# A change to a kernel

A Trainium2 kernel in Tile for eight cores. Each change is traced through the code before it is run; then its result is given, and at the end why.

## The inputs

From the reference program:

~~~python
kernel_name = 'mk_conv_preact_d2_conv_nchw192_1a3352'
~~~

The reference program's inputs, by name, type and shape, before any split over the cores:

~~~text
x: bfloat16 [32, 192, 56, 56]
L0_conv_W1: bfloat16 [256, 192]
L0_conv_b1: bfloat16 [256]
L0_conv_Wv: bfloat16 [256, 192]
L0_conv_bv: bfloat16 [256]
L0_conv_W2: bfloat16 [192, 256]
L0_conv_b2: bfloat16 [192]
L0_conv_alpha: bfloat16 [1]
L0_conv_beta: bfloat16 [1]
L1_conv_qkv_w: bfloat16 [576, 192]
L1_conv_qkv_b: bfloat16 [576]
L1_conv_proj_w: bfloat16 [192, 192]
L1_conv_proj_b: bfloat16 [192]
L1_conv_bias_table: bfloat16 [49, 6]
~~~

## The kernel

This version passes the check below. Parts that the changes do not touch are left out, as marked.

~~~python
import numpy as np
import concourse.bass as bass
import concourse.tile as tile
from concourse import mybir
F32 = mybir.dt.float32
BF = mybir.dt.bfloat16
AF = mybir.ActivationFunctionType
OP = mybir.AluOpType
AX = mybir.AxisListType
NI = 4
C = 192
HW = 56
PX = HW * HW
GROUPS = [list(range(8))]
def input_shard_spec():
    return {"x": (("core_a", "core_b", "hbm"), None, None, None)}
def yx(ap):
    return ap.rearrange("c (y x) -> c y x", x=HW)
class K:
    pass
def setup(k):
    nc, tc, ins = k.nc, k.tc, k.ins
    cp = k.const
    ps = k.ps0
    ident = cp.tile([128, 128], BF, name="ident")
    nc.gpsimd.memset(ident[:], 1.0)
    nc.gpsimd.affine_select(out=ident[:], in_=ident[:], pattern=[[-1, 128]], compare_op=OP.is_equal, fill=0.0, base=0, channel_multiplier=1)
    k.ident = ident
    G = cp.tile([96, 96], F32, name="G")
    nc.gpsimd.memset(G[:], 1.0 / 6)
    Gv = G[:].rearrange("p (g e) -> p g e", e=6)
    nc.gpsimd.affine_select(out=Gv, in_=Gv, pattern=[[-6, 16], [0, 6]], compare_op=OP.is_ge, fill=0.0, base=0, channel_multiplier=1)
    nc.gpsimd.affine_select(out=Gv, in_=Gv, pattern=[[6, 16], [0, 6]], compare_op=OP.is_ge, fill=0.0, base=5, channel_multiplier=-1)
    k.G = G
    hm = cp.tile([128, 2, 4, 8, 4], BF, name="hm")
    nc.gpsimd.memset(hm[:], 0.0)
    hs = cp.tile([128, 2, 8], BF, name="hs")
    nc.gpsimd.memset(hs[:], 0.0)
    BO = cp.tile([128, 128], F32, name="BO")
    nc.gpsimd.memset(BO[:], 0.0)
    for a in range(4):
        p = slice(32 * a, 32 * a + 32)
        nc.gpsimd.memset(BO[p, p], 1.0)
        for dt in range(2):
            nc.gpsimd.memset(hm[p, dt, :, 4 * dt + a, :], 1.0)
            nc.gpsimd.memset(hs[p, dt, 4 * dt + a:4 * dt + a + 1], 1.0)
    k.hm, k.hs, k.BO = hm, hs, BO
    ones = cp.tile([128, 32], BF, name="ones")
    nc.gpsimd.memset(ones[:], 1.0)
    k.ones = ones
    left = cp.tile([112, 4], F32, name="left")
    nc.gpsimd.memset(left[:], 1.0)
    nc.gpsimd.affine_select(out=left[:], in_=left[:], pattern=[[-28, 4]], compare_op=OP.is_ge, fill=0.0, base=0, channel_multiplier=1)
    nc.gpsimd.affine_select(out=left[:], in_=left[:], pattern=[[28, 4]], compare_op=OP.is_ge, fill=0.0, base=13, channel_multiplier=-1)
    lr = cp.tile([112, 2], F32, name="lr")
    nc.vector.tensor_reduce(out=lr[:, 0:1], in_=left[:], axis=AX.X, op=OP.add)
    nc.vector.tensor_scalar(out=lr[:, 1:2], in0=lr[:, 0:1], scalar1=-1.0, scalar2=1.0, op0=OP.mult, op1=OP.add)
    PI = cp.tile([112, 7, 4], BF, name="PI")
    nc.vector.memset(PI[:], 0.0)
    nc.vector.tensor_copy(out=PI[:, 0:4, 0:2], in_=lr[:].unsqueeze(1).broadcast_to([112, 4, 2]))
    nc.vector.tensor_copy(out=PI[:, 3:7, 2:4], in_=lr[:].unsqueeze(1).broadcast_to([112, 4, 2]))
    nc.gpsimd.affine_select(out=PI[:, 3, 0:2], in_=PI[:, 3, 0:2], pattern=[[0, 2]], compare_op=OP.is_ge, fill=0.0, base=55, channel_multiplier=-1)
    nc.gpsimd.affine_select(out=PI[:, 3, 2:4], in_=PI[:, 3, 2:4], pattern=[[0, 2]], compare_op=OP.is_ge, fill=0.0, base=-56, channel_multiplier=1)
    k.PI = cp.tile([112, 7, 8, 4], BF, name="PIh")
    nc.vector.tensor_copy(out=k.PI[:], in_=PI[:].unsqueeze(2).broadcast_to([112, 7, 8, 4]))
def setup_weights(k):
    nc, ins = k.nc, k.ins
    cp, ps, ident = k.const, k.ps0, k.ident
    def load_cast_col(name, dram_ap, shape):
        t = cp.tile(shape, BF, name=name + "_b")
        nc.sync.dma_start(out=t[:], in_=dram_ap)
        f = cp.tile(shape, F32, name=name)
        nc.vector.tensor_copy(out=f[:], in_=t[:])
        return f
    W1n = cp.tile([128, 2, 193], BF, name="W1n")
    nc.sync.dma_start(out=W1n[:, :, 0:192], in_=ins["L0_conv_W1"].rearrange("(t d) c -> d t c", t=2))
    with nc.allow_non_contiguous_dma(reason="bias columns"):
        nc.sync.dma_start(out=W1n[:, :, 192:193], in_=ins["L0_conv_b1"].rearrange("(t d o) -> d t o", t=2, o=1))
        k.b1 = load_cast_col("b1", ins["L0_conv_b1"].rearrange("(t d) -> d t", t=2), [128, 2])
        k.b2 = load_cast_col("b2", ins["L0_conv_b2"].rearrange("(t d) -> d t", t=2), [96, 2])
        qb = cp.tile([128, 4], BF, name="qkb_b")
        nc.gpsimd.memset(qb[:], 0.0)
        b = ins["L1_conv_qkv_b"]
        for o, s, w, c in ((0, 0, 128, 0), (0, 192, 128, 1), (0, 128, 64, 2), (64, 320, 64, 2)):
            nc.sync.dma_start(out=qb[o:o + w, c:c + 1], in_=b[s:s + w].rearrange("(d o) -> d o", o=1))
        k.qkb = cp.tile([128, 4], F32, name="qkb")
        nc.vector.tensor_copy(out=k.qkb[:], in_=qb[:])
        k.pb = load_cast_col("pb", ins["L1_conv_proj_b"].rearrange("(t d) -> d t", t=2), [96, 2])
        ab = cp.tile([112, 2], BF, name="ab_b")
        nc.sync.dma_start(out=ab[:, 0:1], in_=ins["L0_conv_alpha"].unsqueeze(0).broadcast_to([112, 1]))
        nc.sync.dma_start(out=ab[:, 1:2], in_=ins["L0_conv_beta"].unsqueeze(0).broadcast_to([112, 1]))
        k.nab = cp.tile([112, 2], F32, name="nab")
        nc.vector.tensor_scalar(out=k.nab[:], in0=ab[:], scalar1=-1.0, scalar2=None, op0=OP.mult)
    k.W1n = W1n
    wl = k.wload
    def transposed(name, src, n_out, n_in, step, dst_p, dst_t, brow=None):
        nt = n_out // step
        nat = wl.tile([step, nt, n_in], BF, name=name + "_n")
        nc.sync.dma_start(out=nat[:], in_=src.rearrange("(t d) c -> d t c", t=nt))
        rows = dst_p + (1 if brow is not None else 0)
        T = cp.tile([rows, dst_t, n_out], BF, name=name)
        for ct in range(dst_t):
            for t0 in range(0, nt, 4):
                n = min(4, nt - t0)
                pt = ps.tile([dst_p, 4, step], BF, name="tp", tag="m")
                for t in range(n):
                    nc.tensor.transpose(pt[:, t, :], nat[:, t0 + t, ct * dst_p:(ct + 1) * dst_p], ident[0:step, 0:step])
                nc.vector.tensor_copy(out=T[0:dst_p, ct, t0 * step:(t0 + n) * step], in_=pt[:, 0:n, :].rearrange("p a b -> p (a b)"))
        if brow is not None:
            nc.sync.dma_start(out=T[dst_p:dst_p + 1, dst_t - 1, :], in_=brow.unsqueeze(0))
        return T
    k.W1T = transposed("W1T", ins["L0_conv_W1"], 256, 192, 128, 96, 2, ins["L0_conv_b1"])
    k.WvT = transposed("WvT", ins["L0_conv_Wv"], 256, 192, 128, 96, 2, ins["L0_conv_bv"])
    k.W2T = transposed("W2T", ins["L0_conv_W2"], 192, 256, 96, 128, 2)
    k.qkvT = transposed("qkvT", ins["L1_conv_qkv_w"], 576, 192, 96, 96, 2, ins["L1_conv_qkv_b"])
    k.wC = cp.tile([96, 2, 128], BF, name="wC")
    nc.vector.tensor_copy(out=k.wC[:, :, 0:64], in_=k.qkvT[0:96, :, 128:192])
    nc.vector.tensor_copy(out=k.wC[:, :, 64:128], in_=k.qkvT[0:96, :, 320:384])
    pn = wl.tile([96, 2, 192], BF, name="pw_n")
    nc.sync.dma_start(out=pn[:], in_=ins["L1_conv_proj_w"].rearrange("(t d) c -> d t c", t=2))
    k.pT = cp.tile([128, 2, 192], BF, name="pT")
    nc.vector.memset(k.pT[:], 0.0)
    for c, w in ((0, 128), (1, 64)):
        pt = ps.tile([128, 2, 96], BF, name="tp", tag="m")
        for t in range(2):
            nc.tensor.transpose(pt[0:w, t, :], pn[:, t, 128 * c:128 * c + w], ident[0:96, 0:96])
        nc.vector.tensor_copy(out=k.pT[0:w, c, :], in_=pt[0:w].rearrange("p a b -> p (a b)"))
WIDE = 22
LV = 32
UROW = 14 * LV
CLS = [(4, 18), (1, 20), (1, 20), (0, 18)]
QX0 = [0, 11, 25, 38]
def setup_mask(k):
    nc, ins = k.nc, k.ins
    cp, wl = k.const, k.wload
    Tn = wl.tile([6, 49], BF, name="Tn")
    with nc.allow_non_contiguous_dma(reason="bias table"):
        nc.sync.dma_start(out=Tn[:], in_=ins["L1_conv_bias_table"].rearrange("i h -> h i"))
    Te = wl.tile([6, 49], F32, name="Te")
    nc.scalar.activation(out=Te[:], in_=Tn[:], func=AF.Exp)
    B = wl.tile([6, 21, 14, LV], BF, name="B")
    nc.gpsimd.memset(B[:], 0.0)
    for u in range(7):
        for v in range(7):
            i = (6 - u) * 7 + (6 - v)
            nc.gpsimd.tensor_copy(out=B[:, 7 + u, :, v], in_=Te[:, i:i + 1].broadcast_to([6, 14]))
    Z = wl.tile([1, LV], BF, name="Z")
    nc.gpsimd.memset(Z[:], 0.0)
    n = 6 * 21 * UROW
    D = k.dram.tile([LV + n], BF, name="Dmask")
    nc.sync.dma_start(out=D[0:LV].unsqueeze(0), in_=Z[:])
    nc.sync.dma_start(out=D[LV:LV + n].rearrange("(u h f) -> h u f", h=6, u=21), in_=B[:].rearrange("h u c v -> h u (c v)"))
    W = wl.tile([112, 14, 6, WIDE], BF, name="W")
    Dt = D[:]
    for a in range(8):
        off = LV + (7 - a) * 6 * UROW - 1
        src = bass.AP(Dt.tensor, Dt.offset + off, [[LV - 1, 14], [UROW, 84], [1, WIDE]])
        nc.sync.dma_start(out=W[14 * a:14 * a + 14].rearrange("p b h e -> p (b h) e"), in_=src)
    k.Mk = []
    for j in (0, 1, 3):
        e0, w = CLS[j]
        M = cp.tile([112, 6, 14, w], BF, name="Mk%d" % j)
        for h in range(6):
            if True:
                nc.gpsimd.tensor_copy(out=M[:, h], in_=W[:, :, h, e0:e0 + w])
        k.Mk.append(M)
    k.Mk = [k.Mk[0], k.Mk[1], k.Mk[1], k.Mk[2]]
def strip(s):
    return max(0, 8 * s - 3), min(HW, 8 * s + 5)
def krows(t):
    return max(0, 8 * t - 3), min(HW, 8 * t + 11)
def av_pieces(s):
    r0, r1 = strip(s)
    for t in (s - 1, s):
        if 0 <= t < 7:
            a, b = krows(t)
            a, b = max(a, r0), min(b, r1)
            for j in range(4):
                yield t, j, a, b
def setup_pad(k):
    nc = k.nc
    cp = k.const
    k.padr = {s: cp.tile([128, 2, strip(s)[1] - strip(s)[0], HW], BF, name="padr%d" % s) for s in (0, 7)}
    k.pade = cp.tile([128, 2, HW, 2, 3], BF, name="pade")
    tot = cp.tile([128, 2], F32, name="padtot")
    for ct in range(2):
        heads = [(32 * h, h) for h in range(4)] if ct == 0 else [(64, 4), (96, 5)]
        lo = 64 if ct else 0
        if ct:
            for s in (0, 7):
                nc.gpsimd.memset(k.padr[s][0:64, ct], 0.0)
            nc.gpsimd.memset(k.pade[0:64, ct], 0.0)
        for s in (3, 0, 1, 2, 4, 5, 6, 7):
            r0, r1 = strip(s)
            den = k.psd.tile([128, r1 - r0, HW], F32, name="dpad", tag="d")
            for g, h in heads:
                first = True
                for t, j, a, b in av_pieces(s):
                    w = CLS[j][1]
                    q = QX0[j]
                    o = 8 * t - 3
                    nc.tensor.matmul(den[g:g + 32, a - r0:b - r0, q:q + w], lhsT=k.ones[0:112, :],
                                     rhs=k.Mk[j][:, h, a - o:b - o, :], start=first, stop=True, skip_group_check=True)
                    first = False
            if s == 3:
                nc.vector.tensor_copy(out=tot[lo:, ct:ct + 1], in_=den[lo:, 4, 28:29])
            if s in (0, 7):
                nc.scalar.activation(out=k.padr[s][lo:, ct], in_=den[lo:], func=AF.Identity, scale=-1.0, bias=tot[lo:, ct:ct + 1])
            else:
                for e in range(2):
                    nc.scalar.activation(out=k.pade[lo:, ct, r0:r1, e, :], in_=den[lo:, :, 53 * e:53 * e + 3], func=AF.Identity, scale=-1.0, bias=tot[lo:, ct:ct + 1])
def group_norm(k, x, xn, order):
    nc, sm = k.nc, k.small
    st = sm.tile([96, 2, 7, 6], F32, name="gst")
    mv = sm.tile([96, 2, 2], F32, name="gmv")
    for ct in range(2):
        for q in range(7):
            nc.vector.bn_stats(out=st[:, ct, q, :], in_=x[:, ct, 448 * q:448 * q + 448])
            yield
        nc.vector.bn_aggr(out=mv[:, ct, :], in_=st[:, ct])
    me = sm.tile([96, 2, 2], F32, name="gme")
    nc.vector.tensor_mul(out=me[:, :, 1], in0=mv[:, :, 0], in1=mv[:, :, 0])
    nc.vector.tensor_add(out=me[:, :, 1], in0=me[:, :, 1], in1=mv[:, :, 1])
    nc.vector.tensor_copy(out=me[:, :, 0], in_=mv[:, :, 0])
    yield
    pg = k.b([96, 2, 2], F32, "pg")
    nc.tensor.matmul(pg[:].rearrange("p a b -> p (a b)"), lhsT=k.G[:], rhs=me[:].rearrange("p a b -> p (a b)"), start=True, stop=True)
    yield
    ge = sm.tile([96, 2, 2], F32, name="gge")
    nc.vector.tensor_copy(out=ge[:], in_=pg[:])
    va = sm.tile([96, 2], F32, name="gva")
    nc.vector.tensor_mul(out=va[:], in0=ge[:, :, 0], in1=ge[:, :, 0])
    nc.vector.tensor_sub(out=va[:], in0=ge[:, :, 1], in1=va[:])
    nc.vector.tensor_scalar(out=va[:], in0=va[:], scalar1=0.0, scalar2=1e-5, op0=OP.max, op1=OP.add)
    yield
    rs = sm.tile([96, 2], F32, name="grs")
    nc.scalar.activation(out=rs[:], in_=va[:], func=AF.Ln)
    nc.scalar.activation(out=rs[:], in_=rs[:], func=AF.Exp, scale=-0.5)
    yield
    nb = sm.tile([96, 2], F32, name="gnb")
    nc.vector.tensor_mul(out=nb[:], in0=ge[:, :, 0], in1=rs[:])
    nc.vector.tensor_scalar(out=nb[:], in0=nb[:], scalar1=-1.0, scalar2=None, op0=OP.mult)
    yield
    n = 0
    for ct in range(2):
        for dst, src in order(xn[0:96, ct, :], x[:, ct, :]):
            if k.starting and n % 2 == 0:
                nc.vector.tensor_scalar(out=dst, in0=src, scalar1=rs[:, ct:ct + 1], scalar2=nb[:, ct:ct + 1], op0=OP.mult, op1=OP.add)
            elif k.starting:
                nc.scalar.activation(out=dst, in_=src, func=AF.Identity, scale=rs[:, ct:ct + 1], bias=nb[:, ct:ct + 1])
            else:
                nc.gpsimd.tensor_scalar(out=dst, in0=src, scalar1=rs[:, ct:ct + 1], scalar2=nb[:, ct:ct + 1], op0=OP.mult, op1=OP.add)
            n += 1
            yield
def region_order(xn, x):
    v = xn.rearrange("c (j r y x) -> c j r y x", r=4, y=4, x=28)
    for r in range(4):
        ry, rx = r // 2, r % 2
        yield v[:, :, r], yx(x)[:, 28 * ry:28 * ry + 28, 28 * rx:28 * rx + 28].rearrange("c (j y) x -> c j y x", y=4)
def block_order(xn, x):
    v = xn.rearrange("c (t j y x) -> c t j y x", j=4, y=8, x=14)
    for j in range(4):
        yield v[:, :, j], x.rearrange("c (t y x) -> c t y x", y=8, x=HW)[:, :, :, 14 * j:14 * j + 14]
def load(k, i):
    x = k.xp.tile([96, 2, PX], BF, name="x")
    src = k.ins["x"][i].rearrange("(t c) h w -> c t (h w)", t=2)
    for ct in range(2):
        k.nc.sync.dma_start(out=x[:, ct, :], in_=src[:, ct, :])
    return x
def split_hi_lo(k, src, hi, lo):
    k.nc.vector.tensor_copy(out=hi, in_=src)
    k.nc.vector.tensor_sub(out=lo, in0=src, in1=hi)
def together(*gens):
    gens = list(gens)
    while gens:
        for g in list(gens):
            if next(g, gens) is gens:
                gens.remove(g)
            else:
                yield
def layer0(k, i, x, xn):
    nc, sm = k.nc, k.small
    yield from group_norm(k, x, xn, region_order)
    def chunk(ct, r, j):
        p = 97 if ct else 96
        return xn[0:p, ct, 448 * j + 112 * r:448 * j + 112 * r + 112]
# ... lines 287 to 289 left out
        pt = k.b([112, 4, 192], BF, "xtp")
# ... lines 291 to 299 left out
    def gather_T(lhs):
        o = k.b([128, 193], F32, "gT")
        for r in range(4):
            for j in range(7):
                nc.tensor.matmul(o[32 * r:32 * r + 32, :], lhsT=lhs(j, r), rhs=xT[:, j, r, 0:193], start=(j == 0), stop=(j == 6))
        return o
    def back(src, dst):
        o = k.b([97, 2, 128], BF, "bk")
        nc.tensor.transpose(o[0:96, 0, :], src[:, 0:96], k.ident[:])
        nc.tensor.transpose(o[0:97, 1, :], src[:, 96:193], k.ident[:])
        yield
        nc.vector.tensor_copy(out=dst[0:96, 0, :], in_=o[0:96, 0, :])
        nc.vector.tensor_copy(out=dst[0:97, 1, :], in_=o[0:97, 1, :])
        yield
    C2 = sm.tile([97, 2, 4, 2, 32], BF, name="C2")
    poolf = sm.tile([128, 193], F32, name="poolf")
    rn = sm.tile([112, 7, 4, 8], F32, name="rn")
    def proj_d(W, rhs, n, name):
        o = k.b([128, 2, n], F32, name)
        for dt in range(2):
            for ct in range(2):
                w = 97 if ct else 96
                nc.tensor.matmul(o[:, dt, :], lhsT=W[0:w, ct, 128 * dt:128 * dt + 128], rhs=rhs[0:w, ct, :], start=(ct == 0), stop=(ct == 1))
        return o
    def norms():
        for j in range(7):
            sq = k.sqp.tile([128, 2, 448], BF, name="sq")
# ... lines 327 to 339 left out
    def centers():
        pp = gather_T(lambda j, r: k.PI[:, j].rearrange("p h m -> p (h m)"))
        yield
        nc.vector.tensor_scalar(out=poolf[:], in0=pp[:], scalar1=1.0 / 196, scalar2=None, op0=OP.mult)
        poolb = sm.tile([128, 193], BF, name="poolb", tag="tb")
        nc.vector.tensor_copy(out=poolb[:], in_=poolf[:])
        yield
        poolh = sm.tile([97, 2, 128], BF, name="poolh", tag="th")
# ... lines 348 to 351 left out
        cqs = sm.tile([128, 2, 16], F32, name="cqs")
        nc.vector.tensor_copy(out=cqs[:], in_=cq[:])
        csq = sm.tile([128, 2, 16], F32, name="csq")
# ... lines 355 to 359 left out
        cr = sm.tile([128, 32], F32, name="cr")
# ... lines 361 to 365 left out
        cn = sm.tile([128, 2, 16], F32, name="cn")
        nc.vector.tensor_mul(out=cn[:].rearrange("p a b -> p (a b)"), in0=cqs[:].rearrange("p a b -> p (a b)"), in1=cr[:])
        cb = sm.tile([128, 2, 4, 8, 4], F32, name="cb")
# ... lines 369 to 372 left out
        ch = sm.tile([128, 2, 128], BF, name="ch", tag="c1")
        cl = sm.tile([128, 2, 128], BF, name="cl")
# ... lines 375 to 377 left out
        for ct in range(2):
# ... lines 379 to 385 left out
        for ct in range(2):
# ... lines 387 to 397 left out
    sg = k.simp.tile([112, 224, 4], F32, name="sg")
    for j0, j1 in ((0, 2), (2, 4), (4, 6), (6, 7)):
        S = k.b([112, j1 - j0, 4, 2, 32], F32, "S0")
        for j in range(j0, j1):
            for r in range(4):
                for ct in range(2):
                    w = 97 if ct else 96
                    nc.tensor.matmul(S[:, j - j0, r].rearrange("p a b -> p (a b)"), lhsT=chunk(ct, r, j), rhs=C2[0:w, ct, r].rearrange("p a b -> p (a b)"), start=(ct == 0), stop=(ct == 1))
            yield
        a, b = 32 * j0, 32 * j1
        v = sg[:, a:b, :]
        hi, lo = (S[:, :, :, u, :].rearrange("p j r f -> p (j r) f") for u in range(2))
        nc.scalar.copy(out=v.rearrange("p (a h) m -> p a (h m)", h=8), in_=hi)
        yield
        nc.vector.tensor_add(out=v.rearrange("p (a h) m -> p a (h m)", h=8), in0=v.rearrange("p (a h) m -> p a (h m)", h=8), in1=lo)
        nc.gpsimd.tensor_tensor(out=v, in0=v, in1=rn[:, a:b].unsqueeze(2).broadcast_to([112, b - a, 4]), op=OP.mult)
        yield
    sgf = sg[:].rearrange("p a m -> p (a m)")
    nc.scalar.activation(out=sgf, in_=sgf, func=AF.Exp, scale=k.nab[:, 0:1], bias=k.nab[:, 1:2])
    yield
    nc.vector.tensor_scalar(out=sgf, in0=sgf, scalar1=1e19, scalar2=1.0, op0=OP.min, op1=OP.add)
    yield
    nc.scalar.activation(out=sgf, in_=sgf, func=AF.Ln)
    nc.scalar.activation(out=sgf, in_=sgf, func=AF.Exp, scale=-1.0)
    yield
    mx = sm.tile([112, 224], F32, name="mx")
    nc.vector.tensor_reduce(out=mx[:], in_=sg[:], axis=AX.X, op=OP.max)
    yield
    eqt = k.simp.tile([128, 896], BF, name="eqt", tag="e")
    eq = eqt[0:112].rearrange("p (a m) -> p a m", m=4)
    nc.vector.tensor_tensor(out=eq, in0=sg[:], in1=mx[:].unsqueeze(2).broadcast_to([112, 224, 4]), op=OP.is_ge)
    yield
    mk = k.simp.tile([112, 224, 4], BF, name="mk")
    acc = sm.tile([112, 224], BF, name="acc")
# ... lines 432 to 439 left out
    sim = k.simp.tile([112, 7, 4, 32], BF, name="sim")
    nc.vector.tensor_mul(out=sim[:].rearrange("p j r f -> p (j r f)"), in0=sgf, in1=mk[:].rearrange("p a m -> p (a m)"))
    mkv = mk[:].rearrange("p (j rh) m -> p j (rh m)", j=7)
    yield
    pa = gather_T(lambda j, r: sim[:, j, r, :])
    yield
    agb = sm.tile([128, 193], BF, name="agb", tag="tb")
    nc.vector.tensor_add(out=agb[:], in0=pa[:], in1=poolf[:])
    yield
    ag = sm.tile([97, 2, 128], BF, name="ag", tag="th")
    yield from back(agb, ag)
    pn = k.b([128, 1], F32, "pn")
    for j in range(7):
        nc.tensor.matmul(pn[:], lhsT=mkv[:, j, :], rhs=k.ones[0:112, 0:1], start=(j == 0), stop=(j == 6))
    yield
    rc = sm.tile([128, 1], F32, name="rc")
    nc.vector.tensor_scalar(out=rc[:], in0=pn[:], scalar1=1.0, scalar2=None, op0=OP.add)
    nc.vector.reciprocal(out=rc[:], in_=rc[:])
    yield
    av = proj_d(k.WvT, ag, 128, "av")
    yield
    avm = sm.tile([128, 2, 128], BF, name="avm", tag="c1")
    nc.vector.tensor_mul(out=avm[:].rearrange("p a b -> p (a b)"), in0=av[:].rearrange("p a b -> p (a b)"), in1=k.hm[:].rearrange("p t r h m -> p (t r h m)"))
    yield
    pz = k.b([128, 192], F32, "pz")
    for dt in range(2):
        nc.tensor.matmul(pz[:], lhsT=avm[:, dt, :], rhs=k.W2T[:, dt, :], start=(dt == 0), stop=(dt == 1))
    yield
    for r in range(4):
        p = slice(32 * r, 32 * r + 32)
        nc.vector.tensor_scalar(out=k.Zr[p, r, :], in0=pz[p, :], scalar1=rc[p, 0:1], scalar2=None, op0=OP.mult)
    yield
    k.phase = "dve2"
    simt = k.simp.tile([128, 896], BF, name="simt", tag="e")
    simT = simt[:, 0:784].rearrange("p (j q) -> p j q", j=7)
    for j0, j1 in ((0, 4), (4, 7)):
        pt = k.b([128, j1 - j0, 112], BF, "smt")
        for j in range(j0, j1):
            nc.tensor.transpose(pt[:, j - j0, :], sim[:, j].rearrange("p r f -> p (r f)"), k.ident[0:112, 0:112])
        yield
        nc.vector.tensor_copy(out=simT[:, j0:j1], in_=pt[:])
        yield
    for ct in range(2):
        for r in range(4):
            ry, rx = r // 2, r % 2
            for j0, j1 in ((0, 4), (4, 7)):
                n = 4 * (j1 - j0)
                o = k.b([96, n, 28], F32, "o0")
                nc.tensor.matmul(o[:].rearrange("p a b -> p (a b)"), lhsT=k.Zr[:, r, 96 * ct:96 * ct + 96], rhs=simT[:, j0:j1].rearrange("p a b -> p (a b)"), start=True, stop=True)
                yield
                xv = yx(x[:, ct, :])[:, 28 * ry + 4 * j0:28 * ry + 4 * j0 + n, 28 * rx:28 * rx + 28]
                nc.vector.scalar_tensor_tensor(out=xv, in0=o[:], scalar=k.b2[:, ct:ct + 1], in1=xv, op0=OP.add, op1=OP.add)
                yield
def background(k):
    for i in range(NI):
        xn = k.xn[(2 * i) % 3]
        k.phase = "dve"
        yield from layer0(k, i, k.xs[i], xn)
        xn = k.xn[(2 * i + 1) % 3]
        yield from group_norm(k, k.xs[i], xn, block_order)
        k.ready = i + 1
        k.phase = ""
        yield
def on_act(k):
    k.turn += {"act": 0.1, "dve": 0.9, "dve2": 0.9, "": 0.5}[k.phase]
    if k.turn >= 1:
        k.turn -= 1
        return True
    return False
def qkv_uses(k, i, qk=(), v=()):
    nc = k.nc
    xn = k.xn[(2 * i + 1) % 3]
    def use(w, t, evs, raster=False):
        box = []
        def mm():
            o = k.f([128, 448], F32, "qkp")
            box.append(o)
            for ct in range(2):
                rhs = xn[0:96, ct, 448 * t:448 * t + 448]
                d = o[:]
                if raster:
                    rhs = rhs.rearrange("c (j y x) -> c y j x", j=4, x=14)
                    d = d.rearrange("c (y j x) -> c y j x", j=4, x=14)
                nc.tensor.matmul(d, lhsT=w(ct), rhs=rhs, start=(ct == 0), stop=(ct == 1))
        def ev():
            for e in evs:
                e(box[0])
        return mm, ev
    def act_bias(dst, p, c, shape=None):
        def e(o):
            src = o[p] if shape is None else shape(o[p])
            if on_act(k):
                nc.scalar.activation(out=dst, in_=src, func=AF.Identity, bias=k.qkb[p, c:c + 1])
            else:
                nc.vector.tensor_scalar(out=dst, in0=src, scalar1=k.qkb[p, c:c + 1], scalar2=None, op0=OP.add)
        return e
    vec_bias = act_bias
    full, lo, hi = slice(0, 128), slice(0, 64), slice(64, 128)
    def spread(kt, kz, heads, c):
        def e(o):
            for h in heads:
                g = 32 * (h % 4)
                s = g + (64 if c else 0)
                nc.sync.dma_start(out=kz[g:g + 32, h, :], in_=kt[s:s + 32, c, :])
        return e
    def q_c(t):
        dst = k.qC[lo, 448 * t:448 * t + 448].rearrange("c (y j x) -> c y j x", j=4, x=14)
        return act_bias(dst, lo, 2, lambda o: o.rearrange("c (j y x) -> c y j x", j=4, x=14))
    for t in qk:
        kt = k.kp.tile([128, 2, 448], BF, name="kt")
        kz = k.kz[k.nkz % 3]
        k.nkz += 1
        k.kt[i, t] = kz
        yield use(lambda ct: k.qkvT[0:96, ct, 192:320], t, [vec_bias(kt[:, 0, :], full, 1), spread(kt, kz, range(4), 0)])
        yield use(lambda ct: k.wC[:, ct, :], t, [q_c(t), vec_bias(kt[hi, 1, :], hi, 2), spread(kt, kz, (4, 5), 1)])
        yield use(lambda ct: k.qkvT[0:96, ct, 0:128], t, [act_bias(k.qA[:, 448 * t:448 * t + 448], full, 0)], True)
    for t in v:
        V = k.Vp.tile([112, 4, 192], BF, name="V")
        k.V[i, t] = V
        for j0 in (0, 2):
            box = []
            def mm(j0=j0, box=box):
                o = k.f([112, 2, 192], F32, "vp")
                box.append(o)
                for jj in range(2):
                    j = j0 + jj
                    for ct in range(2):
                        w = 97 if ct else 96
                        kb = xn[0:w, ct, 448 * t + 112 * j:448 * t + 112 * j + 112]
                        nc.tensor.matmul(o[:, jj, :], lhsT=kb, rhs=k.qkvT[0:w, ct, 384:576], start=(ct == 0), stop=(ct == 1))
            def ev(j0=j0, box=box, V=V):
                if not on_act(k):
                    nc.vector.tensor_copy(out=V[:, j0:j0 + 2, :], in_=box[0][:])
                else:
                    nc.scalar.copy(out=V[:, j0:j0 + 2, :], in_=box[0][:])
            yield mm, ev
SCALE = 32 ** -0.5
def av_steps(k, i, s, fq):
    nc = k.nc
    r0, r1 = strip(s)
    R = r1 - r0
    n = R * HW
    x = k.xs[i]
    st = {}
    pieces = list(av_pieces(s))
    flat = lambda t: t.rearrange("p a b -> p (a b)")
    def pads(dst, ct):
        if s in (0, 7):
            nc.tensor.matmul(flat(dst[:]), lhsT=k.ident[:], rhs=flat(k.padr[s][:, ct]), start=True, stop=True, skip_group_check=True)
        else:
            for e in range(2):
                nc.tensor.matmul(dst[:, :, 53 * e:53 * e + 3], lhsT=k.ident[:], rhs=k.pade[:, ct, r0:r1, e, :], start=(e == 0), stop=True, skip_group_check=True)
    def piece(m, half):
        t, j, a, b = pieces[m]
# ... lines 594 to 597 left out
        P = k.P[i, t, j]
        V = k.V[i, t]
# ... lines 600 to 608 left out
            nc.tensor.matmul(st["den"][g:g + 32, a - r0:b - r0, q0:q0 + w], lhsT=k.ones[0:112, :], rhs=rhs, start=False, stop=True, skip_group_check=True)
    def begin_a():
        st["den"] = k.nd([128, R, HW], "den")
        st["num"] = k.nd([128, R, HW], "num")
        st["at"] = k.at[k.nat % 2]
        k.nat += 1
        pads(st["den"], 0)
    def begin_b():
        st["den"] = st["num"] = k.nd([128, R, HW], "numden")
        pads(st["den"], 1)
    def rcp_a():
        rd = st["rd"] = k.rdp.tile([128, 448], F32, name="rd")
        nc.scalar.activation(out=rd[:, 0:n], in_=flat(st["den"][:]), func=AF.Ln)
        nc.scalar.activation(out=rd[:, 0:n], in_=rd[:, 0:n], func=AF.Exp, scale=-1.0, accum_out=k.es[:, 336 + 8 * i + s:337 + 8 * i + s])
    def rcp_b():
        rd = st["rd"] = k.rdp.tile([128, 448], F32, name="rd")
        nc.scalar.activation(out=rd[0:64, 0:n], in_=flat(st["den"][64:128]), func=AF.Ln)
        nc.scalar.activation(out=rd[0:64, 0:n], in_=rd[0:64, 0:n], func=AF.Exp, scale=-1.0, accum_out=k.es[0:64, 368 + 8 * i + s:369 + 8 * i + s])
    def mul(half):
        p = slice(0, 64 if half else 128)
        nc.vector.tensor_mul(out=st["at"][p, half, 0:n], in0=flat(st["num"][p]), in1=st["rd"][p, 0:n])
    def proj(co):
        box = []
        def mm():
            o = k.f([96, 448], F32, "pr")
            box.append(o)
            for ct in range(2):
                nc.tensor.matmul(o[:, 0:n], lhsT=k.pT[:, ct, 96 * co:96 * co + 96], rhs=st["at"][:, ct, 0:n], start=(ct == 0), stop=(ct == 1))
        def ev():
            xv = x[:, co, r0 * HW:r1 * HW]
            nc.vector.scalar_tensor_tensor(out=xv, in0=box[0][:, 0:n], scalar=k.pb[:, co:co + 1], in1=xv, op0=OP.add, op1=OP.add)
            if co == 1:
                k.strip_done(i, s)
        return mm, ev
    def finish():
        mul(1)
        fq.append(proj(0))
        fq.append(proj(1))
    def burst(half, m0):
        def e():
            if m0 == 0:
                (begin_b if half else begin_a)()
            for m in range(m0, min(m0 + 4, len(pieces))):
                piece(m, half)
        return e
    A = [burst(0, m) for m in range(0, len(pieces), 4)]
    B = [burst(1, m) for m in range(0, len(pieces), 4)]
    return [None] + A + [None, rcp_a, lambda: mul(0)] + B + [None, rcp_b, finish]
def attention(k):
    nc = k.nc
    slots = [(i, t, j, hp) for i in range(NI) for t in range(7) for j in range(4) for hp in range(3)]
    N = len(slots)
# ... lines 661 to 664 left out
    S = {}
    k.P, k.V, k.kt = {}, {}, {}
    k.nat = 0
    def fstep():
        if pend:
            pend.pop()()
        if fq:
            mm, ev = fq.pop(0)
            mm()
            pend.append(ev)
    def fflush():
        while pend or fq:
            fstep()
    def emit_s(n):
# ... lines 679 to 682 left out
        if hp == 0:
            k.P[i, t, j] = k.Pp.tile([112, 6, 14 * w], BF, name="P", tag="P%d" % w)
        S[n] = k.ps_s.tile([112, 2, 512], F32, name="S")
# ... lines 686 to 690 left out
    def emit_exp(n):
        i, t, j, hp = slots[n]
        a, b = krows(t)
        m = (b - a) * CLS[j][1]
        nc.scalar.activation(out=k.P[i, t, j][:, 2 * hp:2 * hp + 2, 0:m], in_=S.pop(n)[:, :, 0:m], func=AF.Exp, scale=SCALE, accum_out=k.es[0:112, n:n + 1])
    def mask(i, t, j):
        if (i, t, j) in masked:
            return
        masked.add((i, t, j))
        a, b = krows(t)
        o = a - (8 * t - 3)
        P = k.P[i, t, j]
        m = (b - a) * CLS[j][1]
        mk = k.Mk[j][:, :, o:o + b - a, :].rearrange("p h b e -> p h (b e)")
        eng = nc.gpsimd if j == 1 or (j == 2 and t % 2) else nc.vector
        eng.tensor_tensor(out=P[:, :, 0:m], in0=P[:, :, 0:m], in1=mk, op=OP.mult)
    k.mask = mask
    def strip_done(i, s):
        cuts = k.cuts(i)
        if s in cuts:
            c = cuts.index(s)
            r0 = strip(cuts[c - 1])[1] if c else 0
            later.append([8 if i < NI - 1 else 2, lambda: send(k, i, r0, strip(s)[1], later)])
    k.strip_done = strip_done
    fq += qkv_uses(k, 0, (0, 1), (0,))
# ... lines 716 to 718 left out
    for n in range(N):
        i, t, j, hp = slots[n]
        pos = n % 12
        if pos == 0:
            av += av_steps(k, i, t - 1, fq) if t else (av_steps(k, i - 1, 6, fq) + av_steps(k, i - 1, 7, fq) if i else [])
            total = len(av)
            gone = 0
            if t < 6:
                fq += qkv_uses(k, i, (t + 2,) if t < 5 else (), (t + 1,))
            elif i + 1 < NI:
                while k.ready < i + 2:
                    next(k.bg)
                fq += qkv_uses(k, i + 1, (0, 1), (0,))
        if pos == 11:
            while len(fq) > 2 or (pend and fq):
                fstep()
        if n + 1 < N:
# ... lines 736 to 739 left out
        if hp == 1 and n > 2:
            pi, pt, pj, _ = slots[n - 2]
            mask(pi, pt, pj)
        fstep()
        want = total * (pos + 1) // 12
        while gone < want:
            one = av.pop(0)
            gone += 1
            if one:
                one()
        if len(fq) > 10 - pos:
            fstep()
        goal = NB * ((n + 1) / 66 if n < 66 else 1 + (n - 65) / 84)
# ... lines 753 to 757 left out
    for s in (6, 7):
        for one in av_steps(k, NI - 1, s, fq):
            if one:
                one()
# ... lines 762 to 764 left out
NB = 188
LEAD = 50
def run_later(later, n):
    for one in list(later):
        one[0] -= n
        if one[0] <= 0:
            later.remove(one)
            one[1]()
def pieces_of_image(k, i):
    r0 = 0
    for s in k.cuts(i):
        yield i, r0, strip(s)[1]
        r0 = strip(s)[1]
def send(k, i, r0, r1, later):
    nc = k.nc
    every, sem = k.every[i, r0]
    inc = k.cc.remote_dma_broadcast_einops(every[:], k.xs[i][:, :, r0 * HW:r1 * HW], remote_sem=sem, repeat="R p t f -> S R t p f")
    k.cc.wait_inc(sem, inc, acquire=[every[:]])
    def store():
        out = k.out.rearrange("(r i) c h w -> i r c (h w)", i=NI)[i]
        nc.sync.dma_start(out=out[:, :, r0 * HW:r1 * HW], in_=every[:].rearrange("r t p f -> r (t p) f"), cond=k.first)
    later.append([24 if i < NI - 1 else 4, store])
    if r1 == HW and i + 3 < NI:
        later.append([24, lambda: k.xs.append(load(k, i + 3))])
def kernel(tc: tile.TileContext, ins: dict, outs: list) -> None:
    from contextlib import ExitStack
    k = K()
    k.tc, k.nc, k.ins, k.out = tc, tc.nc, {n: v[tuple(slice(None) for _ in v.shape)] for n, v in ins.items()}, outs[0]
    nc = k.nc
    PS = bass.MemoryType.PSUM
    k.cuts = lambda i: [1, 2, 3, 4, 5, 7] if i < NI - 1 else [1, 2, 3, 4, 5, 6, 7]
    k.first = nc.sync.partition_id() == 0
    with ExitStack() as es:
        es.enter_context(nc.allow_low_precision(reason="bf16 operands, float32 sums"))
        es.enter_context(nc.allow_non_contiguous_dma(reason="image rows"))
        pool = lambda name, bufs, **kw: es.enter_context(tc.tile_pool(name=name, bufs=bufs, **kw))
        nc.scalar.preload_act_table_set("natural_log_exp_and_others")
        k.dram = pool("dram", 1, space=bass.MemoryType.DRAM)
        k.const = pool("const", 1)
        k.xp = pool("xp", 3)
        k.small = pool("small", 1)
        k.starting = True
        k.turn, k.phase = 0.0, ""
        k.xs = [load(k, 0)]
        work = pool("work", 1)
        k.simp = pool("simp", 1)
        k.sqp = pool("sqp", 2)
        with tc.tile_pool(name="ps0", bufs=6, space=PS) as ps0, tc.tile_pool(name="psd", bufs=2, space=PS) as psd, tc.tile_pool(name="wload", bufs=1) as wl:
            k.ps0, k.psd, k.wload = ps0, psd, wl
            k.b = k.f = lambda shape, dt, name: ps0.tile(shape, dt, name=name, tag="m")
            k.xn = [work.tile([97, 2, PX], BF, name="xn%d" % v) for v in range(3)]
            setup(k)
            nc.gpsimd.memset(k.xn[0][96:97, 1, :], 1.0)
            k.ready = 0
            k.bg = background(k)
            for _ in range(19):
                next(k.bg)
            setup_weights(k)
            k.xs += [load(k, 1), load(k, 2)]
            k.l256 = k.const.tile([128, 1], F32, name="l256")
            nc.vector.memset(k.l256[:], float(np.log(256.0)))
            for v in (1, 2):
                nc.gpsimd.memset(k.xn[v][96:97, 1, :], 1.0)
            k.xT = work.tile([112, 7, 4, 194], BF, name="xT")
            nc.gpsimd.memset(k.xT[:, :, :, 192:194], 1.0)
            k.Zr = work.tile([128, 4, 192], BF, name="Zr")
            nc.gpsimd.memset(k.Zr[:], 0.0)
            setup_mask(k)
            while k.phase != "dve2":
                next(k.bg)
            setup_pad(k)
            while k.ready < 1:
                next(k.bg)
            k.es = work.tile([128, 400], BF, name="es")
            nc.gpsimd.memset(k.es[:], 0.0)
            k.at = [work.tile([128, 2, 448], BF, name="at%d" % v) for v in range(2)]
            for v in range(2):
                nc.gpsimd.memset(k.at[v][:, 1, :], 0.0)
            k.qA = work.tile([128, PX], BF, name="qA")
            k.qC = work.tile([128, PX], BF, name="qC")
            nc.gpsimd.memset(k.qC[64:128, :], 0.0)
            k.kz = [work.tile([128, 6, 448], BF, name="kz%d" % v) for v in range(3)]
            k.nkz = 0
            for v in range(3):
                nc.gpsimd.memset(k.kz[v][:], 0.0)
        k.starting = False
        k.Pp = pool("Pp", 6)
        k.kp = pool("kp", 1)
        k.Vp = pool("Vp", 4)
        k.rdp = pool("rdp", 1)
        k.ps_s = pool("ps_s", 2, space=PS)
        k.ps_m = pool("ps_m", 4, space=PS)
        k.nd = lambda shape, name: k.ps_m.tile(shape, F32, name=name, tag="m")
        k.b = k.f = lambda shape, dt, name: k.ps_m.tile(shape, dt, name=name, tag="m")
        pcs = [p for i in range(NI) for p in pieces_of_image(k, i)]
        k.every = {}
        for i, r0, r1 in pcs:
            k.every[i, r0] = k.dram.tile([8, 2, 96, (r1 - r0) * HW], BF, name="every%d_%d" % (i, r0))
        with tc.collective(replica_groups=GROUPS, shared_outs=[t[:] for t in k.every.values()], sems=len(pcs)) as k.cc:
            for key, sem in zip(k.every, k.cc.sems):
                k.every[key] = (k.every[key], sem)
            attention(k)
~~~

## The check

Each version is built for the chip and then run in the instruction-level simulator with its race detector on. The run must end, and the outputs must be finite and agree with the reference within bounds. A version can fail by a data race, a semaphore race, a deadlock, NaN or inf, wrong values, a read of memory that it has not written, or a refusal by the build. The simulator fills memory that was never written with NaN and refuses most reads of bytes that still belong to an earlier tile. Tile gives a tile its slot at its first write; tiles of one tag take their slots in the order in which the code first writes them, while other ready work may be reordered; a deadlock over slots is found when the kernel is built.

## Change 1, to the kernel above

~~~diff
--- before.py
+++ after.py
@@ -48,6 +48,8 @@
     ones = cp.tile([128, 32], BF, name="ones")
     nc.gpsimd.memset(ones[:], 1.0)
     k.ones = ones
+    k.ones128 = cp.tile([128, 1], BF, name="ones128")
+    nc.gpsimd.memset(k.ones128[:], 1.0)
     left = cp.tile([112, 4], F32, name="left")
     nc.gpsimd.memset(left[:], 1.0)
     nc.gpsimd.affine_select(out=left[:], in_=left[:], pattern=[[-28, 4]], compare_op=OP.is_ge, fill=0.0, base=0, channel_multiplier=1)
@@ -136,7 +138,7 @@
     Tn = wl.tile([6, 49], BF, name="Tn")
     with nc.allow_non_contiguous_dma(reason="bias table"):
         nc.sync.dma_start(out=Tn[:], in_=ins["L1_conv_bias_table"].rearrange("i h -> h i"))
-    Te = wl.tile([6, 49], F32, name="Te")
+    Te = k.Te = cp.tile([6, 49], F32, name="Te")
     nc.scalar.activation(out=Te[:], in_=Tn[:], func=AF.Exp)
     B = wl.tile([6, 21, 14, LV], BF, name="B")
     nc.gpsimd.memset(B[:], 0.0)
@@ -496,6 +498,7 @@
         k.phase = "dve"
         yield from layer0(k, i, k.xs[i], xn)
         xn = k.xn[(2 * i + 1) % 3]
+        k.nc.sync.dma_start(out=k.X1[:, :, 64 * i:64 * i + HW, :].rearrange("p t y x -> p t (y x)"), in_=k.xs[i][:])
         yield from group_norm(k, k.xs[i], xn, block_order)
         k.ready = i + 1
         k.phase = ""
@@ -786,6 +789,151 @@
     later.append([24 if i < NI - 1 else 4, store])
     if r1 == HW and i + 3 < NI:
         later.append([24, lambda: k.xs.append(load(k, i + 3))])
+LIMIT = 2.0 ** -50
+def check_range(k):
+    nc, cc = k.nc, k.cc
+    nc.vector.tensor_reduce(out=k.ok[:], in_=k.es[:], axis=AX.X, op=OP.add)
+    nc.vector.tensor_scalar(out=k.ok[:], in0=k.ok[:], scalar1=LIMIT, scalar2=None, op0=OP.is_le)
+    sem = k.cc.sems[-1]
+    inc = cc.remote_dma_broadcast_einops(k.oks[:], k.ok[:], remote_sem=sem, repeat="R p f -> S p (R f)")
+    cc.wait_inc(sem, inc, acquire=[k.oks[:]])
+    n = k.small.tile([128, 1], F32, name="okn")
+    nc.vector.tensor_reduce(out=n[:], in_=k.oks[:], axis=AX.X, op=OP.add)
+    nb = k.small.tile([128, 2], BF, name="okb")
+    nc.vector.tensor_copy(out=nb[:, 0:1], in_=n[:])
+    nc.vector.tensor_copy(out=nb[:, 1:2], in_=n[:])
+    o = k.f([1, 2], F32, "okp")
+    nc.tensor.matmul(o[:], lhsT=k.ones128[:], rhs=nb[:], start=True, stop=True)
+    c = k.small.tile([1, 1], mybir.dt.int32, name="okc")
+    nc.vector.tensor_copy(out=c[:], in_=o[0:1, 0:1])
+    return nc.values_load(c[0:1, 0:1], min_val=0, max_val=1024)
+def raster_order(xn, x):
+    yield xn, x
+def guarded(k):
+    from contextlib import ExitStack
+    nc, tc, ins = k.nc, k.tc, k.ins
+    PS = bass.MemoryType.PSUM
+    with ExitStack() as es:
+        pool = lambda name, bufs, **kw: es.enter_context(tc.tile_pool(name=name, bufs=bufs, **kw))
+        cp = pool("g_const", 1)
+        tmp = tc.tile_pool(name="g_tmp", bufs=1)
+        tp = tmp.__enter__()
+        pp = pool("g_ps", 1, space=PS)
+        k.b = lambda shape, dt, name: pp.tile(shape, dt, name=name, tag="gn")
+        WW = 62
+        XP = k.dram.tile([97, 2, 64 * NI + 8, WW], BF, name="g_xp")
+        Y = k.dram.tile([96, 2, 64 * NI, HW], BF, name="g_y")
+        T = tp.tile([6, 49], BF, name="g_T")
+        nc.sync.dma_start(out=T[:], in_=ins["L1_conv_bias_table"].rearrange("i h -> h i"))
+        B = tp.tile([6, 21, 14, LV], BF, name="g_B")
+        nc.vector.memset(B[:], -1e30)
+        for u in range(7):
+            for v in range(7):
+                i = u * 7 + v
+                nc.vector.tensor_copy(out=B[:, 7 + u, :, v], in_=T[:, i:i + 1].broadcast_to([6, 14]))
+        n = 6 * 21 * UROW
+        D = k.dram.tile([LV + n], BF, name="g_D")
+        nc.sync.dma_start(out=D[0:LV].unsqueeze(0), in_=B[0:1, 0, 0, :])
+        nc.sync.dma_start(out=D[LV:LV + n].rearrange("(u h f) -> h u f", h=6, u=21), in_=B[:].rearrange("h u c v -> h u (c v)"))
+        M = cp.tile([112, 14, 6, 20], BF, name="g_M")
+        Dt = D[:]
+        for a in range(8):
+            src = bass.AP(Dt.tensor, Dt.offset + LV + (7 - a) * 6 * UROW, [[LV - 1, 14], [UROW, 84], [1, 20]])
+            nc.sync.dma_start(out=M[14 * a:14 * a + 14].rearrange("p b h e -> p (b h) e"), in_=src)
+        z = tp.tile([97, 34 * WW], BF, name="g_z")
+        nc.vector.memset(z[:], 0.0)
+        rows = 64 * NI + 8
+        for ct in range(2):
+            for r in range(0, rows, 33):
+                m = min(33, rows - r)
+                nc.sync.dma_start(out=XP[:, ct, r:r + m, :].rearrange("p y x -> p (y x)"), in_=z[:, 0:m * WW])
+        for i in range(NI):
+            for ct in range(2):
+                nc.sync.dma_start(out=k.X1[:, ct, 64 * i + HW:64 * i + 64, :].rearrange("p y x -> p (y x)"), in_=z[0:96, 0:8 * HW])
+        tmp.__exit__(None, None, None)
+        fp = pool("g_work", 1)
+        x = k.xp.tile([96, 2, PX], BF, name="x")
+        xn = k.xn[0]
+        for i in range(NI):
+            nc.sync.dma_start(out=x[:], in_=k.X1[:, :, 64 * i:64 * i + HW, :].rearrange("p t y x -> p t (y x)"))
+            for _ in group_norm(k, x, xn, raster_order):
+                pass
+            for ct in range(2):
+                w = 97 if ct else 96
+                nc.sync.dma_start(out=XP[0:w, ct, 64 * i + 3:64 * i + 3 + HW, 3:3 + HW], in_=yx(xn[0:w, ct, :]))
+        with tc.For_i(0, 8 * 8 * NI, 8) as r:
+            for j in range(4):
+                xw = fp.tile([97, 2, 14, 20], BF, name="g_xw")
+                x1 = fp.tile([96, 2, 8, 14], BF, name="g_x1")
+                xq = fp.tile([97, 2, 8, 14], BF, name="g_xq")
+                for ct in range(2):
+                    w = 97 if ct else 96
+                    nc.sync.dma_start(out=xw[0:w, ct], in_=XP[0:w, ct, bass.ds(r, 14), 14 * j:14 * j + 20])
+                    nc.sync.dma_start(out=x1[:, ct], in_=k.X1[:, ct, bass.ds(r, 8), 14 * j:14 * j + 14])
+                    nc.vector.tensor_copy(out=xq[0:w, ct], in_=xw[0:w, ct, 3:11, 3:17])
+                q = fp.tile([96, 2, 112], BF, name="g_q")
+                kk = fp.tile([96, 2, 280], BF, name="g_k")
+                for dst, src, c0, m in ((q, xq, 0, 112), (kk, xw, 192, 280)):
+                    o = pp.tile([96, 2, 512], F32, name="g_qk", tag="qk")
+                    for g in range(2):
+                        for ct in range(2):
+                            w = 97 if ct else 96
+                            nc.tensor.matmul(o[:, g, 0:m], lhsT=k.qkvT[0:w, ct, c0 + 96 * g:c0 + 96 * g + 96], rhs=src[0:w, ct].rearrange("p a b -> p (a b)"), start=(ct == 0), stop=(ct == 1))
+                    nc.vector.tensor_copy(out=dst[:], in_=o[:, :, 0:m])
+                V = fp.tile([100, 3, 192], BF, name="g_V")
+                for c in range(3):
+                    n = 100 if c < 2 else 80
+                    o = pp.tile([100, 192], F32, name="g_v", tag="gn")
+                    for ct in range(2):
+                        w = 97 if ct else 96
+                        nc.tensor.matmul(o[0:n], lhsT=xw[0:w, ct].rearrange("p a b -> p (a b)")[:, 100 * c:100 * c + n], rhs=k.qkvT[0:w, ct, 384:576], start=(ct == 0), stop=(ct == 1))
+                    nc.vector.tensor_copy(out=V[0:n, c], in_=o[0:n])
+                at = fp.tile([128, 2, 112], BF, name="g_at")
+                nc.vector.memset(at[64:128, 1], 0.0)
+                for h in range(6):
+                    g, p = h // 3, 32 * (h % 3)
+                    S = pp.tile([112, 14, 20], F32, name="g_S", tag="S")
+                    nc.tensor.matmul(S[:].rearrange("p a b -> p (a b)"), lhsT=q[p:p + 32, g, :], rhs=kk[p:p + 32, g, :], start=True, stop=True)
+                    l = fp.tile([112, 14, 20], F32, name="g_l")
+                    nc.vector.scalar_tensor_tensor(out=l[:], in0=S[:], scalar=SCALE, in1=M[:, :, h, :], op0=OP.mult, op1=OP.add)
+                    lf = l[:].rearrange("p a b -> p (a b)")
+                    mx = fp.tile([112, 1], F32, name="g_mx")
+                    nc.vector.tensor_reduce(out=mx[:], in_=lf, axis=AX.X, op=OP.max)
+                    nc.vector.tensor_scalar(out=mx[:], in0=mx[:], scalar1=-1.0, scalar2=None, op0=OP.mult)
+                    nc.vector.tensor_scalar(out=lf, in0=lf, scalar1=mx[:, 0:1], scalar2=-100.0, op0=OP.add, op1=OP.max)
+                    e = fp.tile([112, 280], F32, name="g_e")
+                    den = fp.tile([112, 1], F32, name="g_den")
+                    nc.scalar.activation(out=e[:], in_=lf, func=AF.Exp, accum_out=den[:])
+                    nc.vector.reciprocal(out=den[:], in_=den[:])
+                    P = fp.tile([112, 280], BF, name="g_P")
+                    nc.vector.tensor_scalar(out=P[:], in0=e[:], scalar1=den[:, 0:1], scalar2=None, op0=OP.mult)
+                    pt = pp.tile([100, 3, 112], BF, name="g_pt", tag="pt")
+                    PT = fp.tile([100, 3, 112], BF, name="g_PT")
+                    for c in range(3):
+                        n = 100 if c < 2 else 80
+                        nc.tensor.transpose(pt[0:n, c, :], P[:, 100 * c:100 * c + n], k.ident[0:112, 0:112])
+                        nc.vector.tensor_copy(out=PT[0:n, c, :], in_=pt[0:n, c, :])
+                    g, p = h // 4, 32 * (h % 4)
+                    O = pp.tile([32, 112], F32, name="g_O", tag="O")
+                    for c in range(3):
+                        n = 100 if c < 2 else 80
+                        nc.tensor.matmul(O[:], lhsT=V[0:n, c, 32 * h:32 * h + 32], rhs=PT[0:n, c, :], start=(c == 0), stop=(c == 2))
+                    nc.scalar.copy(out=at[p:p + 32, g, :], in_=O[:])
+                y = fp.tile([96, 2, 8, 14], BF, name="g_yb")
+                for co in range(2):
+                    o = pp.tile([96, 8, 14], F32, name="g_pr", tag="gn")
+                    for ct in range(2):
+                        nc.tensor.matmul(o[:].rearrange("p a b -> p (a b)"), lhsT=k.pT[:, ct, 96 * co:96 * co + 96], rhs=at[:, ct, :], start=(ct == 0), stop=(ct == 1))
+                    nc.vector.scalar_tensor_tensor(out=y[:, co], in0=o[:], scalar=k.pb[:, co:co + 1], in1=x1[:, co], op0=OP.add, op1=OP.add)
+                    nc.sync.dma_start(out=Y[:, co, bass.ds(r, 8), 14 * j:14 * j + 14], in_=y[:, co])
+        ev = [k.dram.tile([8, 2, 96, PX], BF, name="g_ev%d" % i) for i in range(NI)]
+        with tc.collective(replica_groups=GROUPS, shared_outs=[t[:] for t in ev], sems=NI) as cc:
+            for i in range(NI):
+                inc = cc.remote_dma_broadcast_einops(ev[i][:], Y[:, :, 64 * i:64 * i + HW, :].rearrange("p t y x -> p t (y x)"), remote_sem=cc.sems[i], repeat="R p t f -> S R t p f")
+                cc.wait_inc(cc.sems[i], inc, acquire=[ev[i][:]])
+        out = k.out.rearrange("(r i) c h w -> i r c (h w)", i=NI)
+        for i in range(NI):
+            nc.sync.dma_start(out=out[i], in_=ev[i][:].rearrange("r t p f -> r (t p) f"), cond=k.first)
 def kernel(tc: tile.TileContext, ins: dict, outs: list) -> None:
     from contextlib import ExitStack
     k = K()
@@ -801,6 +949,7 @@
         nc.scalar.preload_act_table_set("natural_log_exp_and_others")
         k.dram = pool("dram", 1, space=bass.MemoryType.DRAM)
         k.const = pool("const", 1)
+        k.X1 = k.dram.tile([96, 2, 64 * NI, HW], BF, name="X1")
         k.xp = pool("xp", 3)
         k.small = pool("small", 1)
         k.starting = True
@@ -835,8 +984,11 @@
             setup_pad(k)
             while k.ready < 1:
                 next(k.bg)
-            k.es = work.tile([128, 400], BF, name="es")
+            k.ok = work.tile([128, 1], F32, name="ok")
+            k.oks = work.tile([128, 8], F32, name="oks")
+            k.es = work.tile([128, 402], BF, name="es")
             nc.gpsimd.memset(k.es[:], 0.0)
+            nc.vector.tensor_reduce(out=k.es[0:6, 400:401], in_=k.Te[:], axis=AX.X, op=OP.add)
             k.at = [work.tile([128, 2, 448], BF, name="at%d" % v) for v in range(2)]
             for v in range(2):
                 nc.gpsimd.memset(k.at[v][:, 1, :], 0.0)
@@ -848,6 +1000,8 @@
             for v in range(3):
                 nc.gpsimd.memset(k.kz[v][:], 0.0)
         k.starting = False
+        inner = es.enter_context(ExitStack())
+        pool = lambda name, bufs, **kw: inner.enter_context(tc.tile_pool(name=name, bufs=bufs, **kw))
         k.Pp = pool("Pp", 6)
         k.kp = pool("kp", 1)
         k.Vp = pool("Vp", 4)
@@ -860,7 +1014,11 @@
         k.every = {}
         for i, r0, r1 in pcs:
             k.every[i, r0] = k.dram.tile([8, 2, 96, (r1 - r0) * HW], BF, name="every%d_%d" % (i, r0))
-        with tc.collective(replica_groups=GROUPS, shared_outs=[t[:] for t in k.every.values()], sems=len(pcs)) as k.cc:
+        with tc.collective(replica_groups=GROUPS, shared_outs=[t[:] for t in k.every.values()] + [k.oks[:]], sems=len(pcs) + 1) as k.cc:
             for key, sem in zip(k.every, k.cc.sems):
                 k.every[key] = (k.every[key], sem)
             attention(k)
+            safe = check_range(k)
+        inner.close()
+        with tc.If(safe < 1024):
+            guarded(k)
~~~

### Trace

1. The diff, hunk by hunk.
- `setup`: new const tile `ones128` [128,1] BF, memset on gpsimd.
- `setup_mask`: `Te` [6,49] F32 moves from `wload` to `const`.
- `background`: one sync DMA per image, `k.xs[i]` to rows 64i..64i+55 of DRAM `X1`.
- `check_range`: `ok`, `oks`, last semaphore, `okn`, `okb`, `okc`, a PSUM tile of tag `m`, and a register load.
- `raster_order` and `guarded`: second attention path, DRAM `g_xp`, `g_y`, `g_D`, `g_ev*`, pools `g_const`, `g_tmp`, `g_work`, `g_ps`, a `For_i`, a second collective.
- `kernel`: allocates `X1`, `ok`, `oks`; `es` grows 400 to 402 columns; late pools move into `inner`; one more semaphore and shared output; `tc.If(safe < 1024)`.

2. `X1` copy. Does it read x between layer 0 and attention? It stands after `yield from layer0` and before `k.ready = i + 1`. Layer 0's last writer is `out=xv`, traced earlier, and the attention residual update comes later. Tile orders read against write. No yield is added, so `for _ in range(19)` still counts the same steps. Source [96,2,3136] equals destination 56*56. For i=3 the rows are 192..247 of 256.

3. `es` columns. `slots` has 4*7*4*3 = 336 entries, columns 0..335. `rcp_a` uses 336..367; `rcp_b` ends at 368+24+7 = 399. Column 400 gets the sum of `Te` on partitions 0..5; column 401 stays at the memset zero. `Te` is in `const`, so it outlives `wload`. The BF reduce output lies under `allow_low_precision`.

4. Which branch runs? `LIMIT = 2.0 ** -50` with `op0=OP.is_le`: a row passes only with a sum up to 8.9e-16. Rows 0..111 hold sums of exponentials of order one or more, so `ok` is 0 there. Rows 112..127 hold reciprocal sums from `rcp_a`, also far above 1e-15. The count is therefore far below 1024 and `safe < 1024` is true. The guarded path always runs, and its result is what the check sees. Every core receives all eight `ok` columns, so all cores count the same and take the same branch.

5. The count itself. `oks` [128,8] is filled by "R p f -> S p (R f)" and read after `acquire=[k.oks[:]]`. Column sums reach 8, exact in BF; the matmul is [128,1] by [128,2] into [1,2], at most 1024. `sems` has 25+1 entries: images 0..2 give six pieces each, image 3 seven. `zip(k.every, k.cc.sems)` consumes the first 25, so `sems[-1]` is unshared. Do adjacent 4-byte columns from eight cores clobber each other? The Trainium skill (DMA: Bandwidth & Descriptors) says transfers below 512 B do read-modify-write in the SDMA. It does not settle whether neighbours are lost. Here all the `ok` values sent are 0.

6. Space. Printed main-phase bytes per partition: const about 22112, xp 37632, work 83088, simp 8960, sqp 3584, Pp 6*3024+6*3360 = 38304, kp 1792, Vp 6144, rdp 1792. That is 203408 before `small`. Printed `small` tiles come to about 8000, against roughly 212992. The margin is not formed exactly. Growth is Te 196, ones128 2, ok 4, oks 32, es 4, small 16: about 254 bytes before padding. This remains an open, small risk. In the guarded phase `inner.close()` returns 48032 bytes, while `g_tmp` needs 18816+4216+98 and `g_const` 3360; `g_work` needs about 9 KB after `tmp` closes.

7. PSUM in `guarded`. `inner` and `ps0`/`psd` are closed. Tags: `gn` 1 bank, `qk` [96,2,512] F32 2 banks, `S` 1120 B 1, `pt` 672 B 1, `O` 1. Six of eight. Each matmul output stays in one bank, since `o[:, g, 0:m]` with m=280 starts on a bank.

8. The mask `M`. The element is LV + ((7-a+b)*6+h)*448 + 31c + e. For a=0,b=0: u row 7, the first table row. For a=7,b=13: row 13, the last filled. For a=0,b=13: row 20, -1e30. With 31c+e = 32c+(e-c), e>=c gives v=e-c; e<c gives v of at least 19 in the previous column, -1e30. The maximum offset is 125*448+422, inside D. Is the table index reversed wrongly against `(6 - u) * 7 + (6 - v)`? In the old mask the partition is the key; here it is the query. Key row r-3+b minus query row r+a plus 3 is b-a = u, so `u * 7 + v` is right.

9. Padding. Zero fill: 264 rows in 8 pieces of 33, 33*62=2046 of z's 2108. Images land at rows 64i+3..64i+58, columns 3..58. `For_i` trips: r=0 reads XP 0..13; r=48 reads 48..61, where 59..61 are zero; r=56 reads into image 1, but its Y rows 56..63 are never sent; r=248 reads up to 261 of 264. Columns end at 42+20=62. Padded keys include a zero ones-row, so k=v=0 and logit equals bias: the same model as `padr`, which adds exponentials of bias to the denominator only.

10. Unwritten bytes? `xn[0]` row 96 was memset at ct 1 and is never overwritten by `xn[0:96, ...]`. `xw[96,0]` is neither written nor read, since w=96 for ct 0. `X1` gap rows get zeros from z. `at[64:128,1]` is memset; heads 0..3 fill at[:,0], heads 4 and 5 fill at[0:64,1]. V and PT are read only in 0:n, with 100+100+80 = 280 keys.

11. Operands. `q[p:p+32]` and `kk[p:p+32]` start at 0, 32, 64, matching quadrants. Scales: `S*SCALE + M`, max subtracted, clamp at -100, so exponentials are finite and den is at least about 1. `pt` is BF for a BF transpose. Gpsimd touches only SBUF in `group_norm`. The Vector `scalar_tensor_tensor` has one PSUM input. q's bias comes from `qkvT` row 96 with ct 1. All correct.

12. Ordering. XP and Y are DRAM pool tiles, so tracked across the loop. `x` takes an `xp` slot after its old tenant's last send. `out` is written by earlier `store` calls and again in the If; both are sync DMAs to the same bytes and rely on Tile's tracking of writes. The second collective asks for `sems=NI`; each image has one. Its source is DRAM `Y` rather than SBUF; the Trainium skill does not say that this is refused. Whether a collective may sit within an If is builder behaviour that no printed line denies, and all eight cores enter it.

13. The parts left out of `attention`, `av_steps` and `norms` are not changed. Weighing: the inverted-looking limit only forces the slow path, which computes the same function with right indices and initialised bytes. The riskiest access is the second write of `out` after a collective inside the If; `cc.wait_inc(..., acquire=[ev[i][:]])` closes its source side. Remaining risks are the space margin and the collective in a conditional. The forecast is a pass.

Verdict before the run: it passes the check (chance of passing: 66 in 100).

### Result

The version passed the check.

## Why change 1 passed

A near version produced NaN or inf:

~~~text
concourse.bass_interp.WorkerFailure: Worker process crashed during simulation: 1 (exit code 1), 2 (exit code 1), 3 (exit code 1), 4 (exit code 1), 5 (exit code 1), 6 (exit code 1), 7 (exit code 1), 8 (exit code 1)
Worker 1 raised bass_rust.NonfiniteError: X1_102 has 10752 nan elements, 100%
(The other workers' errors are in this exception's `raised`, and on stderr.)
~~~

From that version to this one:

~~~diff
--- before.py
+++ after.py
@@ -848,4 +848,7 @@
                 m = min(33, rows - r)
                 nc.sync.dma_start(out=XP[:, ct, r:r + m, :].rearrange("p y x -> p (y x)"), in_=z[:, 0:m * WW])
+        for i in range(NI):
+            for ct in range(2):
+                nc.sync.dma_start(out=k.X1[:, ct, 64 * i + HW:64 * i + 64, :].rearrange("p y x -> p (y x)"), in_=z[0:96, 0:8 * HW])
         tmp.__exit__(None, None, None)
         fp = pool("g_work", 1)
@@ -984,7 +987,7 @@
             k.ok = work.tile([128, 1], F32, name="ok")
             k.oks = work.tile([128, 8], F32, name="oks")
-            k.es = work.tile([128, 400], BF, name="es")
+            k.es = work.tile([128, 402], BF, name="es")
             nc.gpsimd.memset(k.es[:], 0.0)
-            nc.vector.tensor_reduce(out=k.es[0:6, 399:400], in_=k.Te[:], axis=AX.X, op=OP.add)
+            nc.vector.tensor_reduce(out=k.es[0:6, 400:401], in_=k.Te[:], axis=AX.X, op=OP.add)
             k.at = [work.tile([128, 2, 448], BF, name="at%d" % v) for v in range(2)]
             for v in range(2):
~~~

The place that could most easily break is the padding rows of `X1`. The copy in `background` writes only rows 64i to 64i+55 of each 64-row block, while the loop in `guarded` walks all 256 rows in steps of 8 and loads `k.X1[:, ct, bass.ds(r, 8), 14 * j:14 * j + 14]`. At r = 56, 120, 184 and 248 that load covers exactly the eight gap rows.

The line that keeps it right is the zero fill `k.X1[:, ct, 64 * i + HW:64 * i + 64, :]` from `z`. The near version lacks it and reports "X1_102 has 10752 nan elements, 100%". One such load has 96 * 8 * 14 = 10752 elements, so it was wholly unwritten. The message names no instruction; r = 56, the first gap, is likely.

The rule comes from the check: the simulator fills memory that was never written with NaN. It bites even though `Y` rows 56 to 63 of each block are never sent. `XP` was already zeroed over all 264 rows.

The message also shows that the guarded arm ran, as `LIMIT = 2.0 ** -50` demands: sums of exponentials exceed it and `ok` is 0. So the compared output comes from that arm, whose mask, padding and bias indices hold.

The trace in hindsight. Step 10 decided it: "`X1` gap rows get zeros from z". Step 9 supplied the trip r = 56 that reads them, and step 4 that the guarded arm runs.

One count is wrong. Step 6 says "small 16", but `okn`, `okb` and `okc` take 4 bytes each, 12 in all, so the listed growth is 250 bytes, not 254.

Step 6 left the space margin open, and step 12 rested on the builder's handling of a collective inside `tc.If` with a DRAM source. The pass settles both for the build and the simulator. It also settles the repeated write of `out` there. A chip run is not run.

To carry over. When a fallback loop walks a padded DRAM buffer in fixed steps, compare every row it loads with every row written, including rows whose results are discarded.
